# A change to a kernel

A Trainium2 kernel in raw Bass. Each change is traced through the code before it is run; then its result is given, and at the end why.

## The inputs

From the reference program:

~~~python
kernel_name = 'mk_gnn_preln_d4_gnn_r16_e114c2'
~~~

The reference program's inputs, by name, type and shape:

~~~text
x: float32 [6250, 128]
src: int32 [100000]
dst: int32 [100000]
edge_attr_128: float32 [100000, 128]
edge_attr_3: float32 [100000, 3]
edge_weight: float32 [100000]
L0_gnn_W_self: float32 [128, 128]
L0_gnn_W_neigh: float32 [128, 128]
L0_gnn_bias: float32 [128]
L1_gnn_W1: float32 [128, 128]
L1_gnn_b1: float32 [128]
L1_gnn_W2: float32 [128, 128]
L1_gnn_b2: float32 [128]
L1_gnn_W3: float32 [128, 128]
L1_gnn_b3: float32 [128]
L2_gnn_W_agg: float32 [3, 128, 128]
L2_gnn_W_root: float32 [3, 128, 128]
L2_gnn_b: float32 [3, 128]
L3_gnn_W1: float32 [128, 128]
L3_gnn_as1: float32 [128]
L3_gnn_ad1: float32 [128]
L3_gnn_We1: float32 [3, 128]
L3_gnn_ae1: float32 [128]
L3_gnn_b1: float32 [128]
L3_gnn_g1: float32 [128]
L3_gnn_be1: float32 [128]
L3_gnn_W2: float32 [128, 128]
L3_gnn_as2: float32 [128]
L3_gnn_ad2: float32 [128]
L3_gnn_We2: float32 [3, 128]
L3_gnn_ae2: float32 [128]
L3_gnn_b2: float32 [128]
L3_gnn_g2: float32 [128]
L3_gnn_be2: float32 [128]
L3_gnn_W3: float32 [128, 128]
L3_gnn_as3: float32 [128]
L3_gnn_ad3: float32 [128]
L3_gnn_We3: float32 [3, 128]
L3_gnn_ae3: float32 [128]
L3_gnn_b3: float32 [128]
L3_gnn_g3: float32 [128]
L3_gnn_be3: float32 [128]
~~~

## The kernel

This version passes the check below. Parts that the changes do not touch are left out, as marked.

~~~python
from contextlib import ExitStack
import numpy as np
import concourse.bass as bass
from concourse import mybir
ALU = mybir.AluOpType
ACT = mybir.ActivationFunctionType
F32 = mybir.dt.float32
I32 = mybir.dt.int32
BF16 = mybir.dt.bfloat16
I16 = mybir.dt.int16
U16 = mybir.dt.uint16
AX = mybir.AxisListType
P = 128
N, E, D = 6250, 100000, 128
# ... lines 15 to 18 left out
NCH = -(-NT // CH)
# ... lines 20 to 22 left out
ET = 784
# ... lines 24 to 26 left out
ITERS = ET // BT
# ... lines 28 to 30 left out
TB = 112
NB = ET // TB
ACCW = 6400
# ... lines 34 to 59 left out
PW = 512
PIECES = EPAD // PW
# ... lines 62 to 64 left out
GAT = (5, 6, 7)
GATHERED = (0, 1, 2, 5, 6, 7)
WN = 8
MASKW = NT * WN
WINDOWS = ET
STEPS = ET + WINDOWS - 1
SLABW = 64
SLABS = WINDOWS * WN // SLABW
SLAB_WORDS = NT * SLABW
# ... lines 74 to 87 stand in the diff
UNIT_WORDS = CW * UNIT_TILES
SLOTS = 4
PLANS = -(-(STEPS + 1) // PW)
ALL_PLANS = PLANS + -(-WINDOWS // PW)
AHEAD = 4
def build(nc, a, out):
    ds = bass.ds
    with ExitStack() as ctx:
# ... lines 96 to 113 left out
        dst_tiles = dram("dst_tiles", (P, ET), I32)
        adjacency = dram("adjacency", (P, SLABS * SLAB_WORDS))
        X = sb("X", [P, NT * D])
        H = sb("H", [P, ACCW])
        GT = sb("GT", [P, 2 * NT * D])
        G, T = GT[:, 0:NT * D], GT[:, NT * D:2 * NT * D]
        acc = sb("acc", [P, ACCW])
        RO = sb("RO", [P, 2 * BT, D])
        rows, onehot = RO[:, 0:BT, :], RO[:, BT:2 * BT, :]
        iota_coli = sb("iota_coli", [P, 1], I32)
        src_t = sb("src_t", [P, ET], I32)
# ... lines 125 to 127 left out
        shared = sb("shared", [P, 2 * ET + 2 * PW])
        ex_t, als_t = shared[:, 0:ET], shared[:, ET:2 * ET]
        same_s = sb("same_s", [P, ET])
        last_s = sb("last_s", [P, ET])
        seg0_row = sb("seg0_row", [1, ET], I32)
# ... lines 133 to 136 left out
        iota_int = sb("iota_int", [P, D], I32)
        ident = sb("ident", [P, P])
        before = sb("before", [P, P])
# ... lines 140 to 150 left out
        rank0_row = sb("rank0_row", [1, NT], I32)
        firstpos = sb("firstpos", [P, NT], I32)
        lastpos = sb("lastpos", [P, NT], I32)
# ... lines 154 to 157 left out
        edge_cols = sb("edge_cols", [P, 2], I32)
        carry_cols = sb("carry_cols", [P, 2])
        work = sb("work", [P, PW])
# ... lines 161 to 163 left out
        PS = ctx.enter_context(nc.psum_tensor("PS", [P, 8 * 512], F32))
        iota_ps = PS[:, 8 * 512 - D:8 * 512]
        def bank(b, w=512):
            return PS[:, b * 512:b * 512 + w]
        X3 = X[:].rearrange("p (t f) -> p t f", f=D)
        G3 = G.rearrange("p (t f) -> p t f", f=D)
# ... lines 170 to 196 left out
        shifted_ps, shifted_a_ps = PS[:, 1536:1536 + D], PS[:, 1536 + D:1536 + D + 2]
        scale_row_ps, shift_row_ps = PS[:, 1536:1536 + D], PS[:, 1536 + D:1536 + 2 * D]
        bias_ps, own_weight_ps = PS[:, 3072:3072 + D], PS[:, 3072 + D:3072 + D + NT]
        def stat_at(c):
            at = 2560 + c % 2 * 512
            return PS[:, at:at + width(c)]
        def nodes_in(c):
# ... lines 204 to 221 stand in the diff
                .rearrange("p b (j f) -> p b j f", f=WA)
        def mid_at(c):
            return mid[:, c % 2 * CW:c % 2 * CW + width(c)]
# ... lines 225 to 231 stand in the diff
        perm_in = H[:, HT * (D + NT):HT * (D + NT) + PERM_BLOCKS * D]
        late = H[:, HT * (D + NT) + PERM_BLOCKS * D:ACCW]
        counts_ps = PS[:, 2048:2048 + NT]
        facts_ps = PS[:, 2560:2560 + 4 * NT].rearrange("p (q t) -> p q t", q=4)
        perm_ps = PS[:, 2560:2560 + PERM_BLOCKS * D]
        def filter_bank(p):
            return PS[:, 1536:2048] if p % 2 == 0 else PS[:, 3072:3584]
        def dist_slot(p):
            return shared[:, p % DIST_SLOTS * PW:(p % DIST_SLOTS + 1) * PW]
        def soft_slot(p):
            return shared[:, (DIST_SLOTS + p % 2) * PW:(DIST_SLOTS + 1 + p % 2) * PW]
        def log_slot(p):
            return work[:] if p % 2 else bn[:, 0:PW]
# ... lines 245 to 252 left out
        def scan_tmp(buf, i):
            return buf[:, i * ET:(i + 1) * ET]
# ... lines 255 to 290 left out
        attr = wide(G, 1)
        msg0 = wide(G, 2)
# ... lines 293 to 309 left out
        dst_i, src_i, ew = scan_tmp(G, 0).bitcast(I32), scan_tmp(G, 5).bitcast(I32), scan_tmp(G, 4)
        dst_f, dst_t, first_s = scan_tmp(G, 1), scan_tmp(G, 2), scan_tmp(G, 3)
        w0, w1, w2, cut_s, lo_s = scan_tmp(G, 6), scan_tmp(G, 7), scan_tmp(G, 4), scan_tmp(G, 1), scan_tmp(G, 0)
        bf = G[:, 5 * ET:8 * ET].bitcast(BF16).rearrange("p (q e) -> p q e", q=6)
        lo_bf = G[:, 4 * ET:4 * ET + ET // 2].bitcast(BF16)
        dst_ti = scan_tmp(G, 3).bitcast(I32)
        def by_tile(i):
            return T[0:TB, i * NB * P:(i + 1) * NB * P]
        dst_bi, src_bi = by_tile(0).bitcast(I32), by_tile(1).bitcast(I32)
# ... lines 319 to 335 left out
        Gs = [scan_tmp(G, i) for i in range(8)]
        Hs = [scan_tmp(H, i) for i in range(4)]
        turned = H[0:TB, 4 * ET:4 * ET + NB * P]
        back = H[:, ACCW - 2 * GROUP_WORDS:ACCW]
        at_f = G[:, ET:3 * ET].rearrange("p (j c) -> p j c", c=2)
# ... lines 341 to 343 left out
        scalars3 = G[:, 0:2 * NT].rearrange("p (t c) -> p t c", c=2)
# ... lines 345 to 350 left out
        key_t, slo_t = shared[:, 0:ET], shared[:, ET:2 * ET]
        iota_16 = work[:, 0:PW // 2].bitcast(I16)
        zeros_bf = work[0:3, PW // 2:PW // 2 + MASKW // 2].bitcast(BF16)
        last_dst = nd[0:TB, 0:NB]
        tile_ints = small[0:TB, 64:64 + NB].bitcast(I32)
        tile_window, tile_end = small[0:TB, 72:72 + NB], small[0:TB, 80:80 + NB]
        only_last = small[0:TB, 88:89]
        ones_tiles = small[0:TB, 128:128 + P // 2].bitcast(BF16)
# ... lines 359 to 376 stand in the diff
        def lo_slot(i):
            return bn[:, i % RING * D // 2:(i % RING + 1) * D // 2].bitcast(BF16)
        def mask_slot(i):
            j = i % (RING // 2)
            if i % RING < RING // 2:
                at = 2 * ET + j * MASKW // 2
                return shared[:, at:at + MASKW // 2].bitcast(BF16)
# ... lines 384 to 386 left out
        def steps_by(c):
            return max(0, -(-STEPS * (c - STEP_FROM + 1) // (NG - STEP_FROM)))
# ... lines 389 to 408 left out
        tile_parts = sem("tile_parts")
# ... lines 410 to 419 left out
        tiles_turned = sem("tiles_turned")
        tiles_copied = sem("tiles_copied")
# ... lines 422 to 436 left out
        p_done = sem("p_done")
# ... lines 438 to 517 left out
        slabs_moved = sem("slabs_moved")
# ... lines 519 to 554 left out
            def step(ins, s=own):
                count[s] = count.get(s, 0) + 1
                ins.then_inc(s, 1)
                eng.wait_ge(s, count[s])
            return step
        ctx.enter_context(nc.allow_non_contiguous_dma(reason="a few hundred single words at the start"))
        block = ctx.enter_context(nc.Block())
        @block.sync
        def _(sp):
            sp.wait_ge(pads_set, 1)
            def load(signal, to, of):
                sp.dma_start(to, of).then_inc(signal, 16)
            def edges_by_tile(q, to, name):
                head, to = (NB - 1) * TB * P, blocks_of(to)
                load(edges_in[q], to[:, 0:NB - 1, :], a[name][0:head].rearrange("(b t c) -> t b c", t=TB, c=P))
                for t, n in ((0, 96), (96, E // P - (NB - 1) * TB - 96)):
                    load(edges_in[q], to[t:t + n, NB - 1, :],
                         a[name][head + t * P:head + (t + n) * P].rearrange("(t c) -> t c", c=P))
                t = E // P - (NB - 1) * TB
                load(edges_in[q], to[t:t + 1, NB - 1, 0:E % P], a[name][E // P * P:E].unsqueeze(0))
# ... lines 575 to 591 left out
            def edge_words(signal, to, of, words=1):
                for p, n in ((0, TB), (TB, P - 1 - TB)):
                    load(signal, to[p:p + n, :], of[p * ET * words:(p + n) * ET * words].rearrange("(p j) -> p j", p=n))
                load(signal, to[P - 1:P, 0:SROWS * words], of[(P - 1) * ET * words:E * words].unsqueeze(0))
# ... lines 596 to 626 left out
            def store_edge_rows():
# ... lines 628 to 631 left out
                sp.dma_start(dst_tiles, dst_ti).then_inc(flats_stored, 16)
            def distances(p):
                wait(sp, z_ready[0], p - DIST_SLOTS + 1)
                n = min(PW, E - p * PW)
                sp.dma_start(dist_slot(p)[:, 0:n], a["edge_weight"][p * PW:p * PW + n].unsqueeze(0).broadcast_to([P, n]))\
                    .then_inc(dist_in[p % DIST_SLOTS], 16)
            def store_softs(p):
                sp.wait_ge(soft_made, p + 1)
                sp.dma_start(soft_rows[:, p * PW:(p + 1) * PW], soft_slot(p)).then_inc(soft_stored[p % 2], 16)
# ... lines 641 to 685 left out
            def store_slabs():
                for q in range(SLABS):
                    sp.wait_ge(evacuated, AHEAD + WN * (q + 1))
                    sp.wait_ge(slabs_moved, 16 * (q + 1))
                    sp.dma_start(adjacency[:, q * SLAB_WORDS:(q + 1) * SLAB_WORDS], slab(q)).then_inc(slabs_moved, 16)
                sp.wait_ge(slabs_moved, 16 * (SLABS + 1))
            def load_units(k):
                for c in range(NCH):
                    for u in range(UNITS):
# ... lines 695 to 697 left out
                        elif n == 1:
                            sp.wait_ge(nodes_ready, (turn[2] + 1) * NCH)
                            sp.wait_ge(h_chunks, 3 * NCH + 2)
                        elif n == 2:
                            sp.wait_ge(h_chunks, 3 * NCH + 9)
                        elif n >= SLOTS:
                            sp.wait_ge(units_used, n - SLOTS + 1)
                        of = adjacency[:, c * CH * 2 * SLAB_WORDS:(c * CH * 2 + nslabs(c)) * SLAB_WORDS]\
                            .rearrange("p (s h d) -> p s h d", h=NT, d=SLABW)
                        sp.dma_start(slot_of(n)[:, 0:nslabs(c)],
                                     of[:, :, u * UNIT_TILES:(u + 1) * UNIT_TILES, :]).then_inc(units_in[n % SLOTS], 16)
            for k in range(K):
# ... lines 710 to 717 stand in the diff
                    if k == 0 and c == 0:
                        scan_inputs()
                if k in GAT:
                    l = k - 5
                    sp.wait_ge(attr_space, l + 1)
                    edge_words(attr_again, attr_att, attr_words, 3)
                    with sp.Fori(0, ITERS) as i:
                        for h in range(2):
# ... lines 726 to 744 left out
                    sp.dma_start(G[:, ET:3 * ET], at_first.rearrange("(p j) c -> p (j c)", p=P)).then_inc(first_ld, 16)
# ... lines 746 to 755 left out
                    sp.dma_start(G, perm_rows).then_inc(perm_loaded, 16)
                    for g in range(SG // 2, SG):
                        take_back(g)
                if k == 0:
# ... lines 760 to 765 left out
                    filter_transfers()
                    sp.wait_ge(perm_copied, PERMS)
                    sp.dma_start(perm_rows, G).then_inc(perm_stored, 16)
                if k == 2:
                    store_slabs()
                    sp.dma_start(G, perm_rows).then_inc(perm_loaded, 16)
                if k == 1:
                    sp.wait_ge(perm_stored, 16)
# ... lines 774 to 779 stand in the diff
                        product_transfers(i)
                    with sp.Fori(2, ITERS - 1) as i:
                        product_transfers(i)
                    product_transfers(ITERS - 1)
                    for m in range(BODY_HALVES - 3, BODY_HALVES):
                        store_products(m // 2, m % 2)
            for c in range(NCH):
                sp.wait_ge(out_ready, c + 1)
# ... lines 788 to 794 left out
        def _(pool):
# ... lines 796 to 799 left out
            step(pool.memset(ident[:], 0.0))
            step(pool.affine_select(out=ident[:], in_=ident[:], compare_op=ALU.not_equal, fill=1.0, base=0,
# ... lines 802 to 804 left out
            def at(idx):
                return bass.IndirectOffsetOnAxis(idx, 0)
            for k in GATHERED:
                pool.wait_ge(table_stored, 16 * table_parts[k])
                def gathers(i, h):
# ... lines 810 to 814 left out
                    for j in range(real_tiles(g)):
                        t = g * HT + j
                        pool.indirect_dma_start(rows[:, h * HT + j, :], None, table[k % 2], at(src_t[:, t:t + 1]))\
                            .then_inc(gather_signal(g, j), 16)
                issued = 0
                def in_step_with_logits(l):
                    nonlocal issued
                    i, at = divmod(issued, ISSUES_PER_LOGITS)
                    issued += 1
                    if at == 0 and LOGITS_BEHIND < i < ITERS:
                        pool.wait_ge(al_rows[1], i - LOGITS_BEHIND + l * ITERS)
                def scatter_firsts(l):
                    pool.wait_ge(first_in, l + 1)
                    for t in range(NT):
                        in_step_with_logits(l)
                        pool.indirect_dma_start(at_first, at(firstpos[:, t:t + 1]), nd[:, 2 * t:2 * t + 2], None,
                                                bounds_check=EPAD - 1, oob_is_err=False).then_inc(first_sc, 16)
                def gather_lasts(l):
                    pool.wait_ge(last_st, 16 * (l + 1))
                    pool.wait_ge(last_fill, l + 1)
                    for t in range(NT):
                        pool.indirect_dma_start(nd[:, 2 * t:2 * t + 2], None, at_last, at(lastpos[:, t:t + 1]),
                                                bounds_check=EPAD - 1, oob_is_err=False).then_inc(last_ga, 16)
                def group(l, g):
# ... lines 839 to 844 left out
                    elif g < SG + 2:
# ... lines 846 to 848 left out
                    for j in range(real_tiles(g)):
                        t = g * HT + j
                        in_step_with_logits(l)
                        pool.indirect_dma_start(rows[:, g % 2 * HT + j, :], None, table[k % 2], at(src_t[:, t:t + 1]))\
                            .then_inc(gather_signal(g, j), 16)
                if k == 0:
                    pool.wait_ge(tiles_copied, 1)
                if k in GAT:
# ... lines 857 to 863 left out
                if k == 1:
                    for h in range(2):
                        pool.wait_ge(prod_stored[h], 16 * ITERS)
                    for t in range(NT):
                        pool.indirect_dma_start(acc[:, t * D:(t + 1) * D], None, prod_rows, at(lastpos[:, t:t + 1]),
                                                bounds_check=EPAD - 1, oob_is_err=False).then_inc(node_rows[t // (2 * CH)], 16)
        @block.scalar
        def _(s):
# ... lines 872 to 881 left out
            def deviation(x, to, by_log=False):
# ... lines 883 to 885 left out
                if by_log:
                    step(nc.scalar.activation(to, x, ACT.Ln, bias=col(EPSC)))
                    nc.scalar.activation(to, to, ACT.Exp, scale=-0.5).then_inc(inverse_ready, 1)
                else:
                    nc.scalar.activation(to, x, ACT.Sqrt, bias=col(EPSC)).then_inc(inverse_ready, 1)
# ... lines 891 to 903 left out
            def copy_windows(k, c):
# ... lines 905 to 907 left out
                first = [s.snap(r, min_val=0, max_val=ACCW - D) for r in rank0[0:n]]
# ... lines 909 to 912 left out
            def copy_ranks(k):
# ... lines 914 to 928 left out
                if k in GAT:
# ... lines 930 to 940 left out
            def evacuations():
# ... lines 942 to 944 left out
                for w in range(WINDOWS):
# ... lines 946 to 950 left out
                    if w % WN == 0 and w // WN >= 2:
                        s.wait_ge(slabs_moved, 16 * (w // WN))
                    s.wait_ge(stepped, steps_done[w % LOAD_REGS])
                    at = w % (2 * WN) // WN * SLAB_WORDS + w % WN * WN
                    to = H[:, at:at + SLAB_WORDS].rearrange("p (h d) -> p h d", d=SLABW)[:, :, 0:WN]
                    bank_of = (FIRST_BANK + (w + 1) % BANKS) * 512
                    bank = PS[:, bank_of:bank_of + MASKW]
                    nc.scalar.activation(to, bank.rearrange("p (h d) -> p h d", d=WN), ACT.Copy)
# ... lines 959 to 971 left out
            def copy_perm(m):
# ... lines 973 to 976 left out
                nc.scalar.activation(G[:, m * PERM_BLOCKS * D:m * PERM_BLOCKS * D + w], perm_ps[:, 0:w], ACT.Copy)\
                    .then_inc(perm_copied, 1)
            def softplus_products():
                copy_turned(1, 0)
                for c in range(NCH):
# ... lines 982 to 984 left out
                    step(nc.scalar.activation(flat(G, c), flat(G, c), ACT.Exp))
                    nc.scalar.activation(flat(G, c), flat(G, c), ACT.Ln, bias=1.0).then_inc(ln_out, 1)
# ... lines 987 to 989 left out
            def product_slot(i, h):
                scan_copy(*((i, 0) if h else (i - 1, 1)))
                if real(i + 1):
# ... lines 993 to 996 left out
                    to = half(lnp, h)
                    nc.scalar.activation(to, banks(h), ACT.Relu, bias=bias_cols[:, 3:4], scale=-1.0).then_inc(clamped, 1)
                    s.wait_ge(clamped, m + 1)
                    nc.scalar.activation(to, to, ACT.Exp, bias=col(THIRTY), scale=-1.0).then_inc(exp_done, 1)
                    s.wait_ge(exp_done, m + 1)
                    nc.scalar.activation(to, to, ACT.Ln, bias=1.0).then_inc(ln_done[1], 1)
# ... lines 1003 to 1006 left out
            def first_logs(p):
                s.wait_ge(z_ready[0], p + 1)
                wait(s, soft_made, p - 1)
                to = log_slot(p)
                step(nc.scalar.activation(to, filter_bank(p), ACT.Relu, bias=bias_cols[:, 2:3], scale=-1.0))
                step(nc.scalar.activation(to, to, ACT.Exp, bias=col(THIRTY), scale=-1.0))
                nc.scalar.activation(to, to, ACT.Ln, bias=1.0).then_inc(ln_done[0], 1)
# ... lines 1014 to 1047 left out
            for k in range(K):
# ... lines 1049 to 1054 left out
                elif k in GAT:
                    copies_and_stores(k)
                elif k == 2:
# ... lines 1058 to 1060 left out
                elif k in DENSE:
# ... lines 1062 to 1075 left out
                if k in GAT:
# ... lines 1077 to 1082 left out
                if k in GAT:
# ... lines 1084 to 1087 left out
        def _(pe):
            mm, tr = nc.tensor.matmul, nc.tensor.transpose
            pe.wait_ge(consts, CONSTS)
            def turn_blocks(values, base):
                for b in range(NB):
                    last = tr(PS[:, block_at(base, b)], blocks_of(values)[:, b, :], ident[0:TB, 0:TB])
                return last
            def turn_lane(values, lane, base):
                for b in range(NB):
                    last = tr(PS[0:1, block_at(base, b)], blocks_of(values)[:, b, lane:lane + 1], ident[0:TB, 0:TB])
                return last
            pe.wait_ge(tile_parts, 1)
            turn_blocks(dst_b, 3072)
            turn_blocks(loc_b, 2048)
            turn_lane(dst_b, 0, 1024).then_inc(tiles_turned, 1)
            pe.wait_ge(tile_parts, 2)
            turn_blocks(src_b, 0).then_inc(tiles_turned, 1)
            pe.wait_ge(tiles_copied, 1)
            pe.wait_ge(first_loads, 16 * FIRST_LOADS)
            tr(PS[:, 0:D], mat(M["ws_raw"]), ident[:])
            tr(PS[:, D:2 * D], mat(M["wn_raw"]), ident[:]).then_inc(tiles_turned, 1)
            pe.wait_ge(tiles_copied, 3)
            turn_lane(dst_b, P - 1, 2048)
            turn_lane(loc_b, P - 1, 3072).then_inc(tiles_turned, 1)
# ... lines 1112 to 1116 left out
            def turn_rows(k, c):
                rows3 = acc3 if k in (1, 4) else H3
                if k == 1:
                    pe.wait_ge(node_rows[c // 2], tiles_of_pair(c // 2) * 16)
                else:
                    pe.wait_ge(h_chunks, k * NCH + c + 1)
                wait(pe, p_copied, c + k * NCH - slack(k))
                for j, t in enumerate(tiles_of(c)):
                    last = tr(turned_at(k, c)[:, j * D:(j + 1) * D], rows3[:, t, :], ident[:])
                last.then_inc(p_turned, 1)
            def multiply_rows(k, c):
                pe.wait_ge(p_copied, c + 1 + k * NCH)
                wait(pe, p_done, c + k * NCH - slack(k))
                for j, t in enumerate(tiles_of(c)):
                    row = mid_at(c)[:, j * D:(j + 1) * D]
                    if k in GAT:
                        last = mm(wide_products(c)[:, j // 2, j % 2, :], row, gat_wa[:, (k - 5) * WA:(k - 4) * WA],
                                  start=True, stop=True)
                    else:
                        last = mm(product_at(k, c)[:, j * D:(j + 1) * D], row, row_matrix[k], start=True, stop=True)
                last.then_inc(p_product, 1)
            def rows_product(k):
                if k == 5:
                    pe.wait_ge(p_done, k * NCH)
                turn_rows(k, 0)
                if k > 5:
                    pe.wait_ge(weights_scaled, k - 5)
                for c in range(NCH):
                    if c + 1 < NCH:
                        turn_rows(k, c + 1)
                    multiply_rows(k, c)
            def to_nodes(k):
# ... lines 1149 to 1173 left out
                if k in GAT:
                    turn_outputs(k)
            def turn_outputs(k):
                for c in range(NCH):
                    pe.wait_ge(h_chunks, (k + 1) * NCH + c + 1)
                    wait(pe, stat_taken, (k - 5) * NCH + c - 1)
                    for j, t in enumerate(tiles_of(c)):
                        last = tr(stat_at(c)[:, j * D:(j + 1) * D], H3[:, t, :], ident[:])
# ... lines 1182 to 1187 left out
                else:
                    mm(scale_row_ps, scale_wide, ident[:], start=True, stop=True)
                    mm(shift_row_ps, shift_wide, ident[:], start=True, stop=True).then_inc(shift_spread, 1)
# ... lines 1191 to 1202 left out
            def turn_perms(m):
                pe.wait_ge(perm_made, m + 1)
                wait(pe, perm_copied, m)
                for j in range(min(PERM_BLOCKS, NT - m * PERM_BLOCKS)):
                    last = tr(perm_ps[:, j * D:(j + 1) * D], perm_in[:, j * D:(j + 1) * D], ident[:])
                last.then_inc(perm_turned, 1)
            def windows_free(k, s):
                if s >= 3:
                    c, b = divmod(s - 3, 2)
                    pe.wait_ge(added[c % 2], c // 2 * HT + (b + 1) * 4 + turn[k] * (ITERS * HT))
            def count_tiles(p):
                pe.wait_ge(tiles_compared, p + 1)
                for b in range(NB):
# ... lines 1216 to 1222 stand in the diff
                                last = mm(to[:, 0:plan_width(p)], part[:, b * P:(b + 1) * P],
# ... lines 1224 to 1234 stand in the diff
                for b in range(BANKS):
                    bank = (FIRST_BANK + b) * 512
                    last = mm(PS[:, bank:bank + MASKW], ones_bf[:], zeros_bf, start=True, stop=True)
                last.then_inc(evacuated, AHEAD)
            window_regs = [pe.alloc_register(f"window{j}") for j in range(LOAD_REGS)]
            window_held = [pe.alloc_register(f"window_held{j}") for j in range(LOAD_REGS)]
            window_of = []
            window_banks = PS[:, FIRST_BANK * 512:(FIRST_BANK + BANKS) * 512]
# ... lines 1243 to 1258 left out
            def edge_pass(k):
                for c in range(NG):
                    h, i = c % 2, c // 2
                    pe.wait_ge(*gathered_by(k, c))
                    pe.wait_ge(onehot_ready[h], i + 1 + turn[k] * ITERS)
                    for j in range(real_tiles(c)):
                        if j % 4 == 0:
                            windows_free(k, 2 * c + j // 4)
                        if c == NG - 1 and j == LH:
                            last.then_inc(multiplied_first, 1)
                            pe.wait_ge(*end_gathered_by(k))
# ... lines 1270 to 1281 stand in the diff
                    if k == 0:
                        if COUNT_FROM < c <= FACTS_AT:
                            for q in range(2):
                                count_nodes(2 * (c - 1 - COUNT_FROM) + q)
                        if c == FACTS_AT + 2:
                            sum_facts()
                        if PERM_FROM < c <= PERM_FROM + PERMS:
                            turn_perms(c - 1 - PERM_FROM)
                        if c == LATE + 1:
                            sum_inputs()
# ... lines 1292 to 1301 stand in the diff
                            adjacency_step(i)
            def dense_pass(k):
                done = (k - 3) * NCH
                of = dense_in_rows(k)
                def add_units(c, units):
                    for u in units:
                        n = (done + c) * UNITS + u
                        pe.wait_ge(units_in[n % SLOTS], 16 * (n // SLOTS + 3))
# ... lines 1310 to 1323 left out
                for c in range(NCH):
                    wait(pe, sums_copied, done + c - 1)
                    add_units(c, range(0, 2))
                    turn_rows(k, c)
# ... lines 1328 to 1330 left out
                    multiply_rows(k, c)
# ... lines 1332 to 1360 left out
            def turn_messages(i, h):
                if real(i):
                    pe.wait_ge(msg_ready, i * 2 + h + 1)
                    wait(pe, scan_copied, i * 2 + h - 1)
                    for j in range(h * HT, (h + 1) * HT):
                        last = tr(PS[:, 2048 + j * D:2048 + (j + 1) * D], msg0[:, j * D:(j + 1) * D], ident[:])
                    last.then_inc(msg_turned, 1)
            def spread_cutoffs(i, h, pick, after, to, done):
                if real(i):
                    pe.wait_ge(cut_in_row[h], (i + 1) * 16)
                    pe.wait_ge(after, i * 2 + h + 1)
                    for q in (2 * h, 2 * h + 1):
                        last = mm(bank(to + q), pick[:], cut_row[:, q * 512:(q + 1) * 512], start=True, stop=True)
                    last.then_inc(done, 1)
            def turn_scans(i, h):
                if real(i):
                    pe.wait_ge(scanned, i * 2 + h + 1)
                    for j in range(h * HT, (h + 1) * HT):
                        last = tr(PS[:, 2048 + j * D:2048 + (j + 1) * D], prod[:, j * D:(j + 1) * D], ident[:])
# ... lines 1380 to 1387 left out
            def carries(n):
                nonlocal n_carry
                for _ in range(n):
                    n_carry += 1
                    pe.wait_ge(carry_in_ready, n_carry)
                    tr(PS[0:1, 3072:3072 + P], carry_cols[:, 0:1], ident[:])
                    tr(PS[0:1, 3072 + P:3072 + 2 * P], carry_cols[:, 1:2], ident[:]).then_inc(carry_rows, 1)
                    pe.wait_ge(carry_scanned, n_carry)
                    tr(PS[:, 3584:3585], carry_row[0:1, 3 * P:4 * P], ident[0:1, 0:1]).then_inc(carry_cols_out, 1)
            def attention(l):
# ... lines 1398 to 1422 left out
                for b in range(NB):
                    last = tr(PS[0:TB, 3072 + b * P:3072 + (b + 1) * P], als_t[:, b * TB:(b + 1) * TB], ident[:])
                last.then_inc(turn_out, 1)
                pe.wait_ge(turn_blk, l + 1)
                carries(5)
                pe.wait_ge(ex_loaded, 16 * (l + 1))
                for b in range(NB):
                    o = 2048 + (b // 4) * 512 + (b % 4) * TB
# ... lines 1431 to 1436 stand in the diff
                    for i in (-1, 0):
                        for h in range(2):
                            product_slot(i, h)
                    with pe.Fori(1, ITERS - 2) as i:
                        for h in range(2):
                            product_slot(i, h)
# ... lines 1443 to 1448 stand in the diff
                    dense_pass(k)
                    continue
                elif k in GAT:
                    attention(k - 5)
                    weighted_pass(k)
                else:
                    edge_pass(k)
                to_nodes(k)
        @block.vector
        def _(v):
# ... lines 1459 to 1462 left out
            memset(blocks_of(dst_bi)[:, NB - 1, :], N)
            memset(blocks_of(src_bi)[:, NB - 1, :], 0)
# ... lines 1465 to 1489 left out
            step(scan(loc_b, within, changes, 0.0, ALU.mult, ALU.add), tile_parts)
            def keep_tile_ends():
                step(copy(last_dst.unsqueeze(2), blocks_of(dst_b)[:, :, P - 1:P]))
            def take_src_by_tile():
                v.wait_ge(edges_in[1], 16 * 4)
                step(copy(src_b, src_bi), tile_parts)
            def take_tiles(to, base, turned_so_far):
                v.wait_ge(tiles_turned, turned_so_far)
                low, high = two_banks(base)
                step(copy(to[:, 0:4 * TB], low))
                step(copy(to[:, 4 * TB:ET], high), tiles_copied)
            def first_ranks():
                v.wait_ge(tiles_turned, 4)
# ... lines 1503 to 1505 left out
                for base, op in ((2048, ALU.not_equal), (3072, ALU.add)):
                    for (lo, hi), x in zip(parts, two_banks(base)):
                        n = min(hi, ET - 1) - lo
                        to = row_a[:, lo + 1:lo + 1 + n]
                        step(tt(to, to, x[0:1, 0:n], op))
# ... lines 1511 to 1513 left out
            def layer_one_weights():
                v.wait_ge(first_loads, 16 * FIRST_LOADS)
                step(ts(bias_cols[:, 2:3], bias_cols[:, 0:1], -1.0, 30.0, ALU.mult, ALU.add))
                v.wait_ge(tiles_turned, 3)
                step(copy(mats[:, M["ws"] * D:(M["wn"] + 1) * D], PS[:, 0:2 * D]))
            def in_parts(parts, x):
                step(copy(parts[0], x))
                step(tt(x, x, parts[0], ALU.subtract))
                step(copy(parts[1], x))
                step(tt(x, x, parts[1], ALU.subtract))
                step(copy(parts[2], x))
            def cutoff_turns():
# ... lines 1526 to 1528 left out
                stt(w0, ew, 0.1, w0, ALU.mult, ALU.subtract).then_inc(cut_in, 1)
# ... lines 1530 to 1542 left out
            def cutoffs():
                step(ts(lo_s.bitcast(I32), src_i, P - 1, None, ALU.bitwise_and))
# ... lines 1545 to 1551 left out
            def edge_rows():
                step(copy(lo_bf, lo_s.bitcast(I32)))
            def low_digits():
                step(copy(dst_ti, dst_t), flats_ready)
                step(ts(dst_t.bitcast(I32), dst_ti, P - 1, None, ALU.bitwise_and))
                step(copy(lo_t, dst_t.bitcast(I32)))
            def high_digits():
                step(ts(dst_t.bitcast(I32), dst_ti, 7, None, ALU.arith_shift_right))
                step(copy(hi_t, dst_t.bitcast(I32)))
            def src_digits():
                step(ts(srchi_t[:].bitcast(I32), src_t[:], 7, None, ALU.arith_shift_right))
                step(copy(dst_t, srchi_t[:].bitcast(I32)))
# ... lines 1564 to 1650 left out
            def take_product(k, c):
                v.wait_ge(p_product, c + 1 + k * NCH)
                if k in GAT:
                    n, of = len(tiles_of(c)), wide_products(c)
                    pairs, singles = (n // 2, 2) if n > 1 else (1, 1)
                    parts = of[:, 0:pairs, 0:singles, :]
                    copy(scalars3[:, c * CH:c * CH + n, :].rearrange("p (b j) q -> p b j q", j=singles), parts[:, :, :, D:WA])
                    copy(chunk(T3, c).rearrange("p (b j) f -> p b j f", j=singles), parts[:, :, :, 0:D]).then_inc(p_done, 1)
                else:
                    to, of = chunk(T3, c), as_tiles(product_at(k, c))
                    tt(to, of, vec_nodes(bias_vec[k], len(tiles_of(c))), ALU.add).then_inc(p_done, 1)
# ... lines 1662 to 1669 left out
            def add_group(k, c, t, between=None):
# ... lines 1671 to 1673 left out
                first = [v.snap(r, min_val=0, max_val=ACCW - D) for r in seg_regs]
# ... lines 1675 to 1679 left out
                for j in range(n):
# ... lines 1681 to 1686 left out
                    at = acc[:, ds(first[j], D)]
                    tt(at, at, window_at(k, c, j), ALU.add).then_inc(added[h], 1 if j < n - 1 else HT - n + 1)
                    if between:
                        between(j)
            def edge_pass(k):
# ... lines 1692 to 1696 left out
                for c in range(NG):
# ... lines 1698 to 1703 left out
                    if 1 <= c <= NCH:
                        take_product(k, c - 1)
# ... lines 1706 to 1719 left out
            def edge_keys():
                dst8, digit, own, first = (scan_tmp(G, i) for i in range(4))
                v.wait_ge(slabs_moved, 16)
                step(ts(dst8.bitcast(I32), key_t.bitcast(I32), 3, None, ALU.arith_shift_right))
                step(ts(digit.bitcast(I32), key_t.bitcast(I32), WN - 1, None, ALU.bitwise_and))
                step(copy(own, digit.bitcast(I32)))
                step(copy(first, dst8.bitcast(I32)))
                step(stt(own, srchi_t[:], float(WN), own, ALU.mult, ALU.add))
# ... lines 1728 to 1751 stand in the diff
                step(memset(zeros_bf, 0.0))
                step(memset(ones_tiles, 1.0))
                step(copy(tile_ints, last_dst))
                step(ts(tile_ints, tile_ints, 3, None, ALU.arith_shift_right))
                step(copy(tile_window, tile_ints))
                step(ts(only_last, iota_col[0:TB, :], float(TB - 1), BIGPOS, ALU.is_equal, ALU.mult))
                step(tt(tile_window[:, NB - 1:NB], tile_window[:, NB - 1:NB], only_last, ALU.add))
                step(stt(tile_end, iota_row[0:TB, 0:NB], float(TB), tile_window, ALU.mult, ALU.add))
                step(ts(tile_end, tile_end, iota_col[0:TB, :], None, ALU.add))
            def compare_tiles(p):
                w = plan_width(p)
                for b in range(NB):
                    if p < PLANS:
                        last = ts(compared(b)[:, 0:w], iota_16[0:TB, 0:w], float(p * PW), tile_end[:, b:b + 1],
                                  ALU.add, ALU.is_gt)
                    else:
                        last = ts(compared(b)[:, 0:w], iota_16[0:TB, 0:w], float((p - PLANS) * PW + 1),
                                  tile_window[:, b:b + 1], ALU.add, ALU.is_gt)
                step(last, tiles_compared)
            def plan_steps(p):
                n = plan_width(p)
                part = slice(p * PW, p * PW + n)
                v.wait_ge(edges_counted, p + 1)
                w = step_window[:, 0:n]
                step(stt(w, iota_16[:, 0:n], float(p * PW), counted_ps[:, 0:n], ALU.add, ALU.subtract))
                step(ts(window_row[:, part], w[0:1, :], 1.0, None, ALU.add))
                step(ts(w, w, -512.0, None, ALU.mult))
                step(stt(key_cols[:, part], key_ps[:, 0:n], first_key, w, ALU.add, ALU.add))
                step(ts(lo_cols[:, part], lo_ps[:, 0:n], first_lo, None, ALU.add))
            def plan_evacuations(p):
                n, first = plan_width(p), (p - PLANS) * PW
                v.wait_ge(edges_counted, p + 1)
                step(stt(done_row[:, first:first + n], iota_16[0:1, 0:n], float(first + 1), counted_ps[0:1, 0:n],
# ... lines 1785 to 1803 stand in the diff
            def mask_step(i):
                wait(v, stepped, i - RING + 1)
                ts(lo_slot(i), iota_16[:, 0:D], lo_cols[:, i:i + 1], None, ALU.is_equal)
                ts(mask_slot(i), iota_16[:, 0:MASKW], key_cols[:, i:i + 1], None, ALU.is_equal).then_inc(masked, 1)
            def gather_and_build():
                made = 0
                def masks_to(n):
                    nonlocal made
                    while made < min(n, STEPS):
                        mask_step(made)
# ... lines 1814 to 1819 stand in the diff
                        masks_to(begun + LEAD)
                        add_group(2, c, c * HT,
                                  lambda j: masks_to(begun + LEAD + (ended - begun - LEAD) * (j + 1) // HT))
                        masks_to(ended)
                    else:
# ... lines 1825 to 1832 stand in the diff
                for c in range(NCH):
                    g, x = chunk(acc3 if k == 3 else H3, c), chunk(X3, c)
                    v.wait_ge(means_ready, done + c + 1)
                    step(tt(g, as_tiles(means_at(c)), per_node(rcount, c), ALU.mult), means_used)
                    v.wait_ge(p_product, c + 1 + k * NCH)
                    tt(g, g, as_tiles(product_at(k, c)), ALU.add).then_inc(p_done, 1)
                    v.wait_ge(p_done, c + 1 + k * NCH)
# ... lines 1840 to 1865 left out
            def node_facts():
# ... lines 1867 to 1870 left out
                step(tt(earlier, earlier, facts_ps[:, 1, :], ALU.subtract))
# ... lines 1872 to 1876 left out
                step(tt(earlier, earlier, facts_ps[:, 3, :], ALU.subtract))
# ... lines 1878 to 1976 left out
            def mean_layer(k):
                v.wait_ge(p_done, (k + 1) * NCH)
                if k == 2:
                    v.wait_ge(slabs_moved, 16 * (SLABS + 1))
# ... lines 1981 to 1994 left out
            def product_layer():
                for c in range(NCH + 1):
                    if c < NCH:
                        take_product(1, c)
                        v.wait_ge(p_done, c + 1 + NCH)
# ... lines 2000 to 2028 left out
            def attention(k):
                l = k - 5
                step(memset(attr_att, 0.0), attr_space)
                for c in range(NCH):
                    take_product(k, c)
                v.wait_ge(table_stored, 16 * table_parts[k])
                v.wait_ge(p_done, (k + 1) * NCH)
# ... lines 2036 to 2054 left out
                def pick(i, h):
                    at = l * ITERS + i
                    mask = Hs[h][:, 0:HT * NT].rearrange("p (t c) -> p t c", c=NT)
                    cand = PS[:, (4 + h) * 512:(4 + h) * 512 + HT * NT].rearrange("p (t c) -> p t c", c=NT)
                    v.wait_ge(al_done[h], at)
                    v.wait_ge(al_rows[h], at + 1)
# ... lines 2061 to 2076 left out
                step(copy(turned, PS[0:TB, 3072:3072 + NB * P]), turn_blk)
# ... lines 2078 to 2095 left out
                step(tt(Gs[5], Gs[0], at_l[:, :, 1], ALU.subtract), exp_in)
# ... lines 2097 to 2104 left out
            def self_weights(k):
                l = k - 5
                v.wait_ge(p_done, (k + 1) * NCH)
                v.wait_ge(last_ga, 16 * NT * (l + 1))
                step(tt(amax_n, nd3[:, :, 1], self_n, ALU.max))
                step(tt(exs_n, self_n, amax_n, ALU.subtract), exp_in)
# ... lines 2111 to 2119 left out
            def attention_layer(k):
# ... lines 2121 to 2137 left out
                step(tt(shift_col, affine[:, 2 * l + 1:2 * l + 2], shift_col, ALU.subtract))
# ... lines 2139 to 2155 left out
            for k in range(K):
# ... lines 2157 to 2172 left out
                if k in DENSE:
                    dense_layer(k)
                    continue
                if k in GAT:
                    attention(k)
                if k > 0:
                    if k not in GAT:
                        zero_acc(k)
# ... lines 2181 to 2186 stand in the diff
                    attention_layer(k)
                elif k == 2:
                    gather_and_build()
                    mean_layer(2)
                else:
                    edge_pass(k)
                    mean_layer(k)
CONSTS = 6
# ... lines 2195 to 2214 left out
~~~

## The check

Each version is built for the chip and then run in the instruction-level simulator with its race detector on. The run must end, and the outputs must be finite and agree with the reference within bounds. A version can fail by a data race, a semaphore race, a deadlock, NaN or inf, wrong values, a read of memory that it has not written, or a refusal by the build. The simulator fills memory that was never written with NaN and refuses most reads of bytes that still belong to an earlier tile.

## Change 1, to the kernel above

~~~diff
--- before.py
+++ after.py
@@ -74,14 +74,13 @@
 LOAD_REGS = 8
 BANKS = 4
 FIRST_BANK = 3
-PLAN_FROM = 2
-STEP_FROM = 9
+STEP_FROM = 7
 LEAD = 6
 ISSUES_PER_LOGITS = 7
 LOGITS_BEHIND = 8
 FIRST_KEY = 44
-TILES_TURNED = 4
-TILES_COPIED = 3
+RISES_TURNED = 5
+RISES_TAKEN = 4
 RING = 8
 UNIT_TILES = 7
 UNITS = NT // UNIT_TILES
@@ -204,18 +203,16 @@
             return min(N - c * CH * P, width(c))
         def turned_at(k, c):
             if k == 2:
-                at = 1536
+                at = 1536 + c % 2 * 512
             else:
                 at = 2048 if k in SAGE else 2560 + c % 2 * 512
             return PS[:, at:at + width(c)]
         def product_at(k, c):
             if k == 2:
-                at = 2048
+                at = 2560 + c % 2 * 512
             else:
                 at = 2560 if k in SAGE else c % 2 * 512
             return PS[:, at:at + width(c)]
-        def chunks_beside(c):
-            return range(max(0, 2 * c), min(NCH, 2 * c + 2))
         def wide_products(c):
             at = c % 2 * 1024
             return PS[:, at:at + 1024].rearrange("p (b w) -> p b w", b=2)[:, :, 0:2 * WA]\
@@ -225,7 +222,7 @@
         def tiles_of_pair(d):
             return min(NT, 2 * (d + 1) * CH) - 2 * d * CH
         def slack(k):
-            return 0 if k in (0, 2, 3, 4) else 1
+            return 0 if k in (0, 3, 4) else 1
         lo_t, hi_t = G[:, 0:ET], G[:, ET:2 * ET]
         lo_digit = H[:, 0:HT * D].bitcast(BF16).rearrange("p (h a b) -> p h a b", h=2, b=D)
         hi_digit = H[:, HT * D:HT * D + HT * NT].bitcast(BF16).rearrange("p (h a b) -> p h a b", h=2, b=NT)
@@ -359,18 +356,17 @@
         key_cols, lo_cols = (G[:, i * (STEPS + 1):(i + 1) * (STEPS + 1)] for i in range(2))
         window_row = G[0:1, 2 * (STEPS + 1):3 * (STEPS + 1)].bitcast(I32)
         done_row = G[0:1, 3 * (STEPS + 1):3 * (STEPS + 1) + WINDOWS].bitcast(I32)
-        key_rise, lo_rise = scan_tmp(G, 4), scan_tmp(G, 5)
         first_key, first_lo = cols[:, FIRST_KEY:FIRST_KEY + 1], cols[:, FIRST_KEY + 1:FIRST_KEY + 2]
         rise_rows = G[0:TB, 0:NB * P]
         key_parts = [shared[0:TB, q * NB * P // 2:(q + 1) * NB * P // 2].bitcast(BF16) for q in range(3)]
-        lo_part = G[0:TB, ACCW - D - NB * P // 2:ACCW - D].bitcast(BF16)
-        step_window = shared[:, 2 * ET:2 * ET + PW]
+        lo_part = shared[0:TB, 3 * NB * P // 2:4 * NB * P // 2].bitcast(BF16)
+        step_window = shared[:, 2 * NB * P:2 * NB * P + PW]
         def compared(b):
             if b < 4:
                 return cut_rows[0:TB, b * PW:(b + 1) * PW]
             return bn[0:TB, (b - 4) * PW // 2:(b - 3) * PW // 2].bitcast(BF16)
         key_ps, lo_ps = PS[:, 5 * 512:6 * 512], PS[:, 6 * 512:7 * 512]
-        rise_ps = PS[0:TB, 5 * 512:5 * 512 + NB * P]
+        key_rise_ps, lo_rise_ps = (PS[0:TB, q * 1024:q * 1024 + NB * P] for q in range(2))
         counted_ps = PS[:, 7 * 512:8 * 512]
         def plan_width(p):
             return min(PW, STEPS + 1 - p * PW) if p < PLANS else min(PW, WINDOWS - (p - PLANS) * PW)
@@ -710,8 +706,6 @@
                 if k in DENSE:
                     load_units(k)
                     continue
-                if k == 2:
-                    sp.dma_start(key_t.bitcast(I32), dst_tiles).then_inc(slabs_moved, 16)
                 for c in range(NCH):
                     sp.wait_ge(h_chunks, k * NCH + c + 1)
                     store_chunk(k, c, H3)
@@ -774,6 +768,7 @@
                     sp.wait_ge(flats_stored, 16 * 8)
                     for h in range(2):
                         sp.wait_ge(soft_stored[h], 16 * NG)
+                    sp.dma_start(key_t.bitcast(I32), dst_tiles).then_inc(slabs_moved, 16)
                     for h in range(2):
                         first_softs(0, h)
                     for i in range(2):
@@ -1216,7 +1211,6 @@
                     last = mm(counted_ps[:, 0:plan_width(p)], ones_tiles, compared(b)[:, 0:plan_width(p)],
                               start=(b == 0), stop=(b == NB - 1))
                 if p < PLANS:
-                    pe.wait_ge(tiles_copied, TILES_COPIED + 2)
                     for to, parts in ((key_ps, key_parts), (lo_ps, [lo_part])):
                         for q, part in enumerate(parts):
                             for b in range(NB):
@@ -1224,11 +1218,11 @@
                                           compared(b)[:, 0:plan_width(p)], start=(q == 0 and b == 0),
                                           stop=(q == len(parts) - 1 and b == NB - 1))
                 last.then_inc(edges_counted, 1)
-            def turn_rises(n):
+            def turn_rises():
                 pe.wait_ge(tile_parts, 3)
-                pe.wait_ge(tiles_copied, TILES_COPIED + n)
-                for b in range(NB):
-                    last = tr(rise_ps[:, b * P:(b + 1) * P], (key_rise, lo_rise)[n][:, b * TB:(b + 1) * TB], ident[:])
+                for to, rise in ((key_rise_ps, key_t), (lo_rise_ps, slo_t)):
+                    for b in range(NB):
+                        last = tr(to[:, b * P:(b + 1) * P], rise[:, b * TB:(b + 1) * TB], ident[:])
                 last.then_inc(tiles_turned, 1)
             def open_banks():
                 pe.wait_ge(tables_ready, 1)
@@ -1270,12 +1264,7 @@
                         r = h * HT + j
                         last = mm(window_at(k, c, j), rows[:, r, :], onehot[:, r, :], start=True, stop=True)
                     last.then_inc(multiplied[h], 1)
-                    if k == 2:
-                        for m in chunks_beside(c - 1):
-                            multiply_rows(k, m)
-                        for m in chunks_beside(c):
-                            turn_rows(k, m)
-                    elif 1 <= c <= NCH:
+                    if k == 0 and 1 <= c <= NCH:
                         multiply_rows(k, c - 1)
                     if k == 0 and c < NCH:
                         turn_rows(k, c)
@@ -1292,10 +1281,10 @@
                         for p in pieces_of(c):
                             first_filter(p)
                     if k == 2:
-                        if 1 <= c <= 2:
-                            turn_rises(c - 1)
-                        if 0 <= c - PLAN_FROM < ALL_PLANS:
-                            count_tiles(c - PLAN_FROM)
+                        if c == 0:
+                            pe.wait_ge(p_done, (k + 1) * NCH)
+                        if c < ALL_PLANS:
+                            count_tiles(c)
                         if c == STEP_FROM:
                             open_banks()
                         for i in range(steps_by(c - 1), steps_by(c)):
@@ -1431,6 +1420,9 @@
                     last = tr(PS[:, o:o + TB], turned[:, b * P:(b + 1) * P], ident[0:TB, 0:TB])
                 last.then_inc(ex_turned, 1)
             for k in range(K):
+                if k == 2:
+                    rows_product(2)
+                    pe.wait_ge(tiles_copied, RISES_TAKEN)
                 if k in GAT:
                     rows_product(k)
                 if k == 1:
@@ -1443,6 +1435,7 @@
                     for i in (ITERS - 2, ITERS - 1):
                         for h in range(2):
                             product_slot(i, h)
+                    turn_rises()
                     rows_product(1)
                     continue
                 elif k in DENSE:
@@ -1728,24 +1721,19 @@
                 step(stt(key_t, first, 512.0, own, ALU.mult, ALU.add))
                 step(ts(digit.bitcast(I32), src_t[:], P - 1, None, ALU.bitwise_and))
                 step(copy(slo_t, digit.bitcast(I32)))
-                for x, start, rise in ((key_t, first_key, key_rise), (slo_t, first_lo, lo_rise)):
+                for x, start in ((key_t, first_key), (slo_t, first_lo)):
                     step(copy(start, x[:, 0:1]))
-                    step(memset(rise[:, ET - 1:ET], 0.0))
-                    last = tt(rise[:, 0:ET - 1], x[:, 1:ET], x[:, 0:ET - 1], ALU.subtract)
-                    if x is key_t:
-                        step(last)
-                step(last, tile_parts)
-            def take_rises(n):
-                v.wait_ge(tiles_turned, TILES_TURNED + n + 1)
-                if n == 0:
-                    step(copy(rise_rows, rise_ps))
-                    step(copy(key_parts[0], rise_rows))
-                    step(tt(rise_rows, rise_rows, key_parts[0], ALU.subtract))
-                    step(copy(key_parts[1], rise_rows))
-                    step(tt(rise_rows, rise_rows, key_parts[1], ALU.subtract))
-                    step(copy(key_parts[2], rise_rows), tiles_copied)
-                else:
-                    step(copy(lo_part, rise_ps), tiles_copied)
+                    step(tt(x[:, 0:ET - 1], x[:, 1:ET], x[:, 0:ET - 1], ALU.subtract))
+                    step(memset(x[:, ET - 1:ET], 0.0), tile_parts if x is slo_t else dve)
+            def take_rises():
+                v.wait_ge(tiles_turned, RISES_TURNED)
+                step(copy(rise_rows, key_rise_ps))
+                step(copy(key_parts[0], rise_rows))
+                step(tt(rise_rows, rise_rows, key_parts[0], ALU.subtract))
+                step(copy(key_parts[1], rise_rows))
+                step(tt(rise_rows, rise_rows, key_parts[1], ALU.subtract))
+                step(copy(key_parts[2], rise_rows))
+                step(copy(lo_part, lo_rise_ps), tiles_copied)
             def step_constants():
                 for q in range(PW // D):
                     step(ts(iota_16[:, q * D:(q + 1) * D], iota_int[:], q * D, None, ALU.add))
@@ -1785,19 +1773,12 @@
                          ALU.add, ALU.add))
             def plans_done():
                 step(copy(iota_ps, iota_row[:]), tables_ready)
-            def plan(c):
-                if c == 0:
-                    edge_keys()
-                if c == 1:
-                    step_constants()
-                if 1 <= c <= 2:
-                    take_rises(c - 1)
-                p = c - PLAN_FROM
+            def plan(p):
                 if 0 < p <= PLANS:
                     plan_steps(p - 1)
                 elif PLANS < p <= ALL_PLANS:
                     plan_evacuations(p - 1)
-                if 0 <= p < ALL_PLANS:
+                if p < ALL_PLANS:
                     compare_tiles(p)
                 if p == ALL_PLANS:
                     plans_done()
@@ -1814,6 +1795,8 @@
                         made += 1
                 for c in range(2):
                     make_onehot(2, c)
+                for c in range(NCH):
+                    take_product(2, c)
                 for c in range(NG):
                     begun, ended = steps_by(c - 1), steps_by(c)
                     if c >= STEP_FROM:
@@ -1825,8 +1808,6 @@
                         add_group(2, c, c * HT)
                     if c + 2 < NG:
                         make_onehot(2, c + 2)
-                    for m in chunks_beside(c - 1):
-                        take_product(2, m)
                     plan(c)
             def dense_layer(k):
                 done = (k - 3) * NCH
@@ -2181,6 +2162,9 @@
                     v.wait_ge(table_stored, 16 * table_parts[k])
                 if k == 1:
                     product_pass()
+                    edge_keys()
+                    step_constants()
+                    take_rises()
                     product_layer()
                 elif k in GAT:
                     weighted_pass(k)
~~~

### Trace

1. The hunks in order.
- Constants: `PLAN_FROM` goes, `STEP_FROM` 9 to 7, `RISES_TURNED = 5`, `RISES_TAKEN = 4`.
- `turned_at(2)` and `product_at(2)` become two-bank rings (banks 3/4 and 5/6); `chunks_beside` goes; `slack(2)` becomes 1.
- `key_rise`/`lo_rise` go. `lo_part` and `step_window` move inside `shared`. `rise_ps` becomes `key_rise_ps` (word 0 on) and `lo_rise_ps` (word 1024 on).
- SP: the `dst_tiles` load moves from layer 2 to layer 1.
- PE: `count_tiles` loses its wait; `turn_rises()` turns both rises at once and runs before `rows_product(1)`; layer 2's products run before its edge pass, followed by a `tiles_copied` wait.
- DVE: `edge_keys` takes the differences in place; `edge_keys`, `step_constants` and `take_rises` run between `product_pass()` and `product_layer()`; `plan` starts at c = 0; layer 2's `take_product` calls come first.

2. Constants. ET = 784, TB = 112, NB = 7, NT = 49. STEPS = 1567, PLANS = ceil(1568/512) = 4, ALL_PLANS = 4 + 2 = 6. Chunks are four tiles (512 words), NCH = 13. `plan(6)` runs `plans_done`, and masks start at c = 7 = `STEP_FROM`. PE's `open_banks` at c = 7 waits `tables_ready`, which DVE raises at c = 6. No cycle there.

3. Counts. The printed `tiles_turned` increments number four before layer 1 (lane, src, weights, last lane), so the new one makes 5 = `RISES_TURNED`. The old `TILES_COPIED = 3` plus one step by `copy(lo_part, lo_rise_ps)` makes 4 = `RISES_TAKEN`. `tile_parts` reaches 3 only at the memset of `slo_t`. These agree.

4. Space in `shared` (1568 + 1024 = 2592 words). `key_parts` take 0–1344, `lo_part` 1344–1792, `step_window` 1792–2304. `key_t` is 0–784 and `slo_t` 784–1568, both overlapped. Are they still being read when overwritten? `take_rises` first waits `tiles_turned` 5, which follows both sets of transposes, so they are finished. Mask slots begin at 1568 and overlap `lo_part`; their first write comes after `plan_evacuations(5)` waited `edges_counted` 6, after the plan matmuls. Closed.

5. In-place difference: `tt(x[:, 0:ET - 1], x[:, 1:ET], x[:, 0:ET - 1], ALU.subtract)`. Output i needs x[i] and x[i+1]; only x[i] is overwritten. The operands are fp32, and the Trainium skill's vector-engine page gives fp32 `tensor_tensor` the 1× mode only, so no second port runs ahead from the middle. The stream is ascending. The tail is zeroed in a following step, and the start was copied earlier. The definition of `dve` is in left-out lines.

6. Moved load: `sp.dma_start(key_t.bitcast(I32), dst_tiles)` follows `flats_stored` 128 and both `soft_stored` waits at 16 * NG. Hence the soft slots have been stored, and softs being made implies distances consumed. `edge_keys` waits `slabs_moved` 16. Closed.

7. Layer 2 rings. For c = 2, `turn_rows` reuses bank 3 after p_copied ≥ 2 + 26 − 1 = 27, covering chunk 0; `multiply_rows` reuses bank 5 after p_done ≥ 27, covering its `take_product`. At c = 12 the thresholds are 37, covering chunk 10. Then PE waits p_done 39 before `count_tiles(0)` uses banks 5 and 6. DVE performs all thirteen `take_product` calls before its first group, so these waits can be met.

8. The layer-1 insertion in PSUM. `key_rise_ps` is PS words 0–896: banks 0 and 1, partitions 0–111. `lo_rise_ps` is 1024–1920: banks 2 and 3. PE then calls `rows_product(1)`. For layer 1, `product_at` returns `c % 2 * 512`, banks 0 and 1, provided 1 is not in `SAGE`, whose definition is left out. Layer 1 is served separately by `product_layer`, and `slack(1)` is 1, which fits the two-bank arm; a one-bank SAGE arm would need slack 0. So chunk 0 overwrites bank 0 and chunk 1 bank 1.

9. Is the DVE read `step(copy(rise_rows, key_rise_ps))` ordered before those writes? PE runs `turn_rises()`, `turn_rows(1, 0)`, `turn_rows(1, 1)`, `multiply_rows(1, 0)`.
- `turn_rows(1, 0)` waits `node_rows[0]`, incremented by Pool gathers whose wait is `prod_stored[h]` at 16 * ITERS. Those are product stores, belonging to `product_pass`, before `take_rises`.
- Its p_copied wait is 0 + 13 − 1 = 12, from layer 0.
- `multiply_rows(1, 0)` waits p_copied 14, the ACT copy of chunk 0 just turned, and p_done 0 + 13 − 1 = 12, from layer 0.
- `multiply_rows(1, 1)` waits p_copied 15 and p_done 13: still layer 0.
- Only chunk 2 waits p_done 14, the first `take_product(1, 0)`, which follows `take_rises` on DVE.

10. Could another edge close it? The sole signal after the read with a PE waiter is `tiles_copied` 4, and PE waits for it at k = 2: `pe.wait_ge(tiles_copied, RISES_TAKEN)`, after all of `rows_product(1)`. ACT's `copy_turned(1, 0)` is partly unseen, but it is unchanged, and in the former code nothing of the rises existed during layer 1; chunk 0's copy precedes `take_product(1, 0)` in dependency. No visible line makes chunk 0 depend on DVE's progress past `product_pass`.

11. Is the overlap real? After `turn_rises` signals `tiles_turned`, DVE begins a copy of 896 columns from banks 0 and 1. If the gathers finished while `edge_keys` ran its dozen or more 784-column passes, PE proceeds straight to chunk 0, and a 512-column product lands in bank 0 around that time. The PSUM page states that TensorE writing and VectorE reading one bank and quadrant raises a collision; two queues are ordered only by semaphores. Slow gathers would hide it in time, but would not create an order.

12. `lo_rise_ps` in banks 2 and 3: `turned_at(1)` is banks 5 and 6 and the products are in 0 and 1, so layer 1's rows leave those alone. Layer 2's first turn in bank 3 needs h_chunks 27, downstream of `product_layer`. That half closes.

13. Weighing: counts, `shared` aliases, the in-place subtraction and the layer-2 rings close. The fault met first is the unordered reuse of banks 0 and 1: PE's layer-1 chunks 0 and 1 against DVE's copy of `key_rise_ps`. Hidden scratch uses of `work` and `small` remain unjudged. The forecast is a reported data race.

Verdict before the run: it fails with a data race (chance of passing: 22 in 100).

### Result

The version failed with a data race.

~~~text
PsumBankConflict: PSUM bank conflict (core 0): PE WRITE(PS) and the earlier DVE READ(PS) both use PSUM bank 0, partitions 0-31, and nothing orders them: the earlier instruction is DVE instruction #2349 and engine PE is only synchronized with DVE instructions through #2335.
Prior Instruction I-74404 : DVE TensorCopy wait:S[tiles_turned]>=5 out=[dt.float32@GT_set:[[12544, 112], [1, 896]]] in=[dt.float32@PS_set:[[4096, 112], [1, 896]]]  update:S[dve]++1
Current Instruction I-31860 :  PE Matmult wait:S[p_done]>=12 out=[dt.float32@PS_set:[[4096, 128], [1, 128]]] in=[dt.float32@mats_set+768:[[1792, 128], [1, 128]], dt.float32@mid_set:[[1024, 128], [1, 128]]] start_tensor_calc=True stop_tensor_calc=True tile_size=(128, 128) tile_position=(0, 0) 
~~~

## Trying a fix

Step 9 found this fault. DVE instruction #2349, the copy from `key_rise_ps` after `tiles_turned` 5, still reads bank 0 when the PE matmult of `multiply_rows(1, 0)`, waiting only `p_done` 12, writes it; PE knows DVE through #2335. The repair needs `tiles_copied` 4 before `rows_product(1)`, which covers banks 0 and 1.

~~~diff
--- before.py
+++ after.py
@@ -1437,4 +1437,5 @@
                             product_slot(i, h)
                     turn_rises()
+                    pe.wait_ge(tiles_copied, RISES_TAKEN)
                     rows_product(1)
                     continue
~~~

The last step of `take_rises` raises `tiles_copied` to 4 after both PSUM reads, and it needs only `tiles_turned` 5, which PE has already signalled, so the wait closes the reuse of banks 0 and 1 without a cycle. The wait at layer 2 becomes redundant and harmless. The remaining risk is a fault hidden behind this one: left-out scratch use of `work`, `small` or `cols` in `product_layer`, or the ACT order in layer 2. Chance of passing: 73 in 100.

The patched version passed the check.

The run confirms that the added wait cures the race; the patched version was not run on a chip. The wait also holds back `turn_rows(1, 0)` and comes after the `key_parts` splits, so overlap is given up. It could stand before `multiply_rows(1, 0)`. "waiting only `p_done` 12" is false: `multiply_rows(1, 0)` also waits `p_copied` 14. "still reads" claims an overlap; the message reports missing order.

## Why change 1 failed

The deciding rule is on the Trainium skill's PSUM page: a TensorE write and a VectorE read of one bank and quadrant need a semaphore between them.

The original kernel turned the rises during layer 2, at word 2560, and waited `TILES_COPIED + 2` before writing `key_ps`; layer 1's products met no rises.

A chip is exposed too: an overlap in time raises PSUM_COLLISION and corrupts data, and an early product overwrites rises.

The trace in hindsight. Step 9 decided it, with the thresholds p_copied 14 and p_done 12. The message's bank also settles step 8's doubt about `SAGE`.

Step 10 is false: "The sole signal after the read with a PE waiter is `tiles_copied` 4". The p_done increment to 14 also follows the read, and PE waits for it at chunk 2, as step 9 says. Its last sentence, "No visible line makes chunk 0 depend on DVE's progress past `product_pass`", is false too: `turn_rises()` waits `tile_parts` 3, which the last step of `edge_keys` raises. Thirteen steps of `step_constants` stand between that step and the copy, which fits the message's #2335 and #2349, so this order ends before the read.

Step 11 is false: "its dozen or more 784-column passes". `edge_keys` has eight passes of 784 columns and two of 783; the rest are single columns.

Step 10 leaned on partly unseen ACT lines; the message confirms they give no order. No step asked who last read banks 0 to 3 before `turn_rises()`; the patched version's run reports no conflict there, nor one over step 13's unjudged `work` and `small`.

To carry over. When a PSUM scratch result moves into banks that a double-buffered product uses next, compute the first two chunks' reuse thresholds: with a slack of one, the previous layer's counts can satisfy them, so the engine that writes the product must be ordered after the scratch's last read by some other wait before its first write to those banks.
